# A change to a kernel

A Trainium2 kernel in raw Bass. Each change is traced through the code before it is run; then its result is given, and at the end why.

## The inputs

The reference program's inputs, by name, type and shape:

~~~text
x: float32 [3125, 64]
src: int32 [53125]
dst: int32 [53125]
edge_attr_3: float32 [53125, 3]
edge_weight: float32 [53125]
L1_gnn_eps: float32 [1]
L2_gnn_W_node: float32 [3, 64, 64]
L2_gnn_W_e1: float32 [3, 3, 64]
L2_gnn_b_e1: float32 [3, 64]
L2_gnn_W_e2: float32 [3, 64, 64]
L2_gnn_b_e2: float32 [3, 64]
L2_gnn_Wa1: float32 [3, 131, 64]
L2_gnn_ba1: float32 [3, 64]
L2_gnn_Wa2: float32 [3, 64, 1]
L2_gnn_ba2: float32 [3, 1]
L2_gnn_bias: float32 [3, 64]
L2_gnn_ln_g: float32 [3, 64]
L2_gnn_ln_b: float32 [3, 64]
L3_gnn_theta_forward: float32 [3, 64, 64]
L3_gnn_theta_backward: float32 [3, 64, 64]
~~~

## The kernel

This version passes the check below. Parts that the changes do not touch are left out, as marked.

~~~python
from contextlib import ExitStack, contextmanager
import concourse.bass as bass
from concourse import mybir
ALU = mybir.AluOpType
ACT = mybir.ActivationFunctionType
AX = mybir.AxisListType
F32 = mybir.dt.float32
BF16 = mybir.dt.bfloat16
I32 = mybir.dt.int32
U32 = mybir.dt.uint32
P = 128
D = 64
@contextmanager
def semaphore(nc, name):
    handle = nc.alloc_semaphore(name=name)
    yield handle
    nc.gpsimd.sem_clear(handle)
    nc.release_semaphore(handle)
def since(engine, sem, value):
    if not isinstance(value, int) or value > 0:
        engine.wait_ge(sem, value)
def rounds(engine, count, body, ahead=1):
    for i in range(ahead):
        body(i)
    with engine.Fori(ahead, count) as i:
        body(i)
# ... lines 27 to 30 left out
        self.blocks = -(-n_nodes // P)
# ... lines 32 to 39 left out
        tiles = n_edges // P + self.buckets
        self.tiles = -(-tiles // self.body) * self.body
        self.rec = 8
        self.dst_tiles = n_edges // P + self.blocks
        assert self.dst_tiles % self.body == 0
        self.split = 32
        self.split_used = 22
        self.ring = 5
        assert self.blocks % self.ring == 0
        self.hops = 10
        self.layers = 3
        self.keep = 0.9
# ... lines 52 to 54 left out
        self.div_mul, self.div_shift = 1311, 15
        assert all(q * self.div_mul >> self.div_shift == q // self.blocks for q in range(self.buckets + 1))
def edges_in(nc, g, S):
    R, NG, B = S.group_rows, S.groups, S.blocks
    with ExitStack() as ctx:
        sb = lambda name, shape, dt: ctx.enter_context(nc.sbuf_tensor(name, shape, dt))
        sem = lambda name: ctx.enter_context(semaphore(nc, name))
# ... lines 62 to 64 left out
        blk_i = [sb("src_blk_i", [R, NG * P], I32), sb("dst_blk_i", [R, NG * P], I32)]
# ... lines 66 to 71 left out
        turned = ctx.enter_context(nc.psum_tensor("turned", [P, 8, 512], F32))
        padded = sem("padded")
        s_in = sem("edges_landed")
        own = sem("split_steps")
        split = sem("rows_split")
# ... lines 77 to 80 left out
        block = ctx.enter_context(nc.Block())
        last = NG - 1
# ... lines 83 to 101 left out
        def _(pool):
            nc.gpsimd.memset(fill[:, :], -1.0).then_inc(filled, 1)
# ... lines 104 to 145 left out
        block = ctx.enter_context(nc.Block())
        @block.gpsimd
        def _(pool):
            nc.gpsimd.iota(g.iota_free[:, :], pattern=[[1, P]], base=0, channel_multiplier=0,
                           allow_small_or_imprecise_dtypes=True).then_inc(made, 1)
            nc.gpsimd.iota(g.iota_part[:, :], pattern=[[0, 1]], base=0, channel_multiplier=1,
                           allow_small_or_imprecise_dtypes=True).then_inc(made, 1)
# ... lines 153 to 160 left out
    B, T = S.blocks, S.in_tiles
# ... lines 162 to 164 left out
        sb = lambda name, shape, dt: ctx.enter_context(nc.sbuf_tensor(name, shape, dt))
        sem = lambda name: ctx.enter_context(semaphore(nc, name))
        dst_hot = sb("dst_hot", [P, T, B], BF16)
# ... lines 168 to 173 left out
        first = sb("first_tile", [B, B], F32)
        end = sb("end_tile", [B, B], F32)
# ... lines 176 to 184 left out
        hot = sem("one_hots")
        counted = sem("tiles_counted")
        copied = sem("counts_copied")
        own = sem("count_steps")
# ... lines 189 to 195 left out
        block = ctx.enter_context(nc.Block())
# ... lines 197 to 214 left out
            def step(ins):
                steps[0] += 1
                ins.then_inc(own, 1)
                dve.wait_ge(own, steps[0])
# ... lines 219 to 272 left out
def tile_tables(nc, g, S):
    B, NT, ND = S.blocks, S.tiles, S.dst_tiles
    NC = -(-(NT + 2) // P)
    with ExitStack() as ctx:
        sb = lambda name, shape, dt: ctx.enter_context(nc.sbuf_tensor(name, shape, dt))
        sem = lambda name: ctx.enter_context(semaphore(nc, name))
        firsts = sb("firsts", [P, B * B + 1], F32)
        le = sb("begun", [P, B * B + 1], F32)
        num = sb("tile_num", [P, NC], F32)
        cnt = sb("buckets_begun", [P, NC], F32)
        bucket = sb("bucket_row", [P, NC * P], F32)
        q_i = sb("q_i", [1, 2, NT], I32)
        d_firsts = sb("dst_firsts_sb", [1, B + 1], F32)
# ... lines 286 to 291 stand in the diff
        own = sem("table_steps")
        cnt_ready = sem("buckets_found")
        bucket_back = sem("bucket_row_landed")
        turned = sem("bucket_row_stored")
        block = ctx.enter_context(nc.Block())
        @block.gpsimd
        def _(pool):
            nc.gpsimd.iota(num[:, :], pattern=[[P, NC]], base=0, channel_multiplier=1,
                           allow_small_or_imprecise_dtypes=True).then_inc(numbered, 1)
            nc.gpsimd.iota(d_num[:, :], pattern=[[1, ND]], base=0, channel_multiplier=0,
                           allow_small_or_imprecise_dtypes=True).then_inc(numbered, 1)
        @block.sync
        def _(sp):
            sp.dma_start(firsts[:, :], g.first_tiles[:].unsqueeze(0).broadcast_to([P, B * B + 1])).then_inc(landed, 16)
            sp.dma_start(d_firsts[:, :], g.dst_firsts[:].unsqueeze(0)).then_inc(landed, 16)
# ... lines 307 to 309 left out
            sp.wait_ge(turned, 16)
            sp.dma_start(bucket[:, :], g.bucket_of[:].unsqueeze(0).broadcast_to([P, NC * P])).then_inc(bucket_back, 16)
        @block.vector
        def _(dve):
            steps = [0]
            def step(ins):
                steps[0] += 1
                ins.then_inc(own, 1)
                dve.wait_ge(own, steps[0])
            dve.wait_ge(landed, 32)
            dve.wait_ge(numbered, 2)
            for c in range(NC):
                ins = nc.vector.tensor_scalar(le[:, :], firsts[:, :], num[:, c:c + 1], 0.0, ALU.is_le, ALU.add,
                                              accum_out=cnt[:, c:c + 1])
# ... lines 324 to 329 stand in the diff
            step(nc.vector.tensor_scalar(g.dst_tab[:, :], d_cnt[:, :], -1.0, None, ALU.add))
            dve.wait_ge(bucket_back, 16)
            step(nc.vector.memset(g.same[:, :], 0.0))
# ... lines 333 to 340 left out
            tab = g.tab
# ... lines 342 to 351 left out
def slot_edges(nc, g, S):
    B, T, CH = S.blocks, S.in_tiles, S.rank_half
    C2 = 2 * CH
    NCH = T // C2
    with ExitStack() as ctx:
        sb = lambda name, shape, dt: ctx.enter_context(nc.sbuf_tensor(name, shape, dt))
        sem = lambda name: ctx.enter_context(semaphore(nc, name))
# ... lines 359 to 374 left out
        look_ps = ctx.enter_context(nc.psum_tensor("look_ps", [P, 4, 512], F32))
        shift_ps = ctx.enter_context(nc.psum_tensor("shift_ps", [P, 4, 512], F32))
        spread_free = sem("spread_free")
        landed = [sem("even_chunk_landed"), sem("odd_chunk_landed")]
# ... lines 379 to 381 left out
        own = sem("slot_steps")
# ... lines 383 to 386 left out
        block = ctx.enter_context(nc.Block())
        NS = 12
# ... lines 389 to 420 left out
                    def step(ins):
                        steps[0] += 1
                        ins.then_inc(own, 1)
                        dve.wait_ge(own, q * NS + steps[0])
# ... lines 425 to 483 left out
        landed = ctx.enter_context(semaphore(nc, "slots_landed"))
        block = ctx.enter_context(nc.Block())
        @block.sync
        def _(sp):
            sp.dma_start(g.recs[:, :, :].rearrange("p t f -> p (t f)"),
                         g.slots[:, :].rearrange("(p t) f -> p (t f)", p=P)).then_inc(landed, 16)
            sp.wait_ge(landed, 16)
# ... lines 491 to 506 left out
def numbers(nc, engine, ap, top):
    _, values = nc.values_load_multi_w_load_instructions(
        ap, engines=[engine], min_val=0, max_val=top,
        skip_runtime_bounds_check_because="stage 3 makes the row from counts of buckets, all of them in this range")
    return values
def build_matrices(nc, g, S):
    B, NT, U = S.blocks, S.tiles, S.body
    H = U // 2
    with ExitStack() as ctx:
# ... lines 516 to 530 stand in the diff
        rec_stage = sb("rec_stage", [P, C2, S.rec])
        index_stage = sb("index_stage", [P, C2], U32)
        copied = sem("records_staged")
        begun = sem("chunk_begun")
        block = ctx.enter_context(nc.Block())
        @block.gpsimd
        def _(pool):
# ... lines 538 to 582 stand in the diff
            top = (B + U - 1) * P
            with sp.Fori(0, NT // U) as i:
                for h in range(2):
                    blk_a, blk_b, row_c, row_w = (
                        numbers(nc, mybir.EngineType.SP, g.tab[0:1, f, bass.ds(i * U + h * H, H)], m)
                        for f, m in ((0, B), (1, B), (2, top), (3, top)))
# ... lines 589 to 598 stand in the diff
        landed = ctx.enter_context(semaphore(nc, "x_landed"))
        block = ctx.enter_context(nc.Block())
        full = (S.blocks - 1) * P
        @block.vector
        def _(dve):
            nc.vector.memset(g.x[:, S.blocks - 1, :], 0.0).then_inc(zero, 1)
        @block.sync
        def _(sp):
            sp.wait_ge(zero, 1)
            sp.dma_start(g.x[:, 0:S.blocks - 1, :], g.x_in[0:full, :].rearrange("(b p) d -> p b d", p=P)).then_inc(landed, 16)
            sp.dma_start(g.x[0:S.last_rows, S.blocks - 1, :], g.x_in[full:S.n, :]).then_inc(landed, 16)
            sp.wait_ge(landed, 32)
def spread(ap, n):
    return ap.unsqueeze(2).broadcast_to([ap.shape[0], ap.shape[1], n])
def degree_scales(nc, g, S):
    B = S.blocks
    with ExitStack() as ctx:
        sb = lambda name, shape, dt=F32: ctx.enter_context(nc.sbuf_tensor(name, shape, dt))
        sem = lambda name: ctx.enter_context(semaphore(nc, name))
        clipped = sb("clipped", [P, 3, B])
        root = sb("root", [P, 3, B])
        inv = sb("inverse_root", [P, 3, B])
# ... lines 621 to 626 stand in the diff
        def _(act):
            act.wait_ge(clip_ready, 1)
            nc.scalar.activation(root[:, :, :], clipped[:, :, :], ACT.Sqrt).then_inc(root_ready, 1)
        @block.vector
        def _(dve):
            steps = [0]
            def step(ins):
                steps[0] += 1
                ins.then_inc(own, 1)
                dve.wait_ge(own, steps[0])
# ... lines 637 to 643 left out
            clip.then_inc(clip_ready, 1)
            dve.wait_ge(root_ready, 1)
            step(nc.vector.reciprocal(inv[:, :, :], root[:, :, :]))
# ... lines 647 to 667 stand in the diff
        def _(sp):
            with sp.Fori(0, repeats) as r:
                for p in range(NP):
                    with sp.Fori(0, B // RING) as i:
                        for s in range(RING):
                            n = (r * NP + p) * B + i * RING + s
                            sp.wait_ge(free, n + 1)
# ... lines 675 to 680 stand in the diff
                    with pe.Fori(0, B // RING) as i:
                        for s in range(RING):
                            n = (r * NP + p) * B + i * RING + s
                            pe.wait_ge(landed[s], (r * NP + p) * (16 * B // RING) + i * 16 + 16)
                            pe.wait_ge(free, n + 1)
                            if s == 0:
                                pe.wait_ge(free, (r * NP + p) * B + RING)
# ... lines 688 to 726 stand in the diff
        sb = lambda n, shape, dt=F32: ctx.enter_context(nc.sbuf_tensor(f"{name}_{n}", shape, dt))
        sem = lambda n: ctx.enter_context(semaphore(nc, f"{name}_{n}"))
# ... lines 729 to 731 left out
        inv = sb("inv", [P, B])
        sq = sb("squares", [P, B, D])
        own = sem("steps")
        var_ready = sem("variance_ready")
        root_ready = sem("root_ready")
        block = ctx.enter_context(nc.Block())
        @block.scalar
        def _(act):
            act.wait_ge(var_ready, 1)
            nc.scalar.activation(root[:, :], var[:, :], ACT.Sqrt).then_inc(root_ready, 1)
        @block.vector
        def _(dve):
            steps = [0]
            def step(ins):
                steps[0] += 1
                ins.then_inc(own, 1)
                dve.wait_ge(own, steps[0])
# ... lines 749 to 761 left out
def first_layers(nc, g, S):
    B = S.blocks
# ... lines 764 to 779 stand in the diff
                sp.dma_start(eps1[:, :], g.eps1_in[:].unsqueeze(0).broadcast_to([P, 1])).then_inc(landed, 16)
            @block.vector
            def _(dve):
# ... lines 783 to 792 stand in the diff
    N = ND // G
    with ExitStack() as ctx:
        sb = lambda name, shape, dt=F32: ctx.enter_context(nc.sbuf_tensor(name, shape, dt))
        sem = lambda name: ctx.enter_context(semaphore(nc, name))
        recs = sb("dst_recs", [P, ND, R])
        left = sb("attr_left", [P, ND, 3])
        parts = sb("split_records", [P, ND, F], BF16)
# ... lines 800 to 805 left out
        ps = ctx.enter_context(nc.psum_tensor("records_ps", [P, 2, 512], F32))
        ps_b = ctx.enter_context(nc.psum_tensor("split_ps", [P, 2, 1024], BF16))
        landed = sem("dst_records_landed")
        own = sem("split_steps")
        copied = sem("records_copied")
        tr = sem("records_transposed")
        ready = sem("turned_ready")
        ready_b = sem("split_turned_ready")
        stored = [sem("even_turned_stored"), sem("odd_turned_stored")]
        block = ctx.enter_context(nc.Block())
# ... lines 816 to 833 left out
            def step(ins):
                steps[0] += 1
                ins.then_inc(own, 1)
                dve.wait_ge(own, steps[0])
# ... lines 838 to 876 left out
    B = S.blocks
    CH = [(c, min(4, B - c)) for c in range(0, B, 4)]
    with ExitStack() as ctx:
        sb = lambda name, shape, dt=F32: ctx.enter_context(nc.sbuf_tensor(f"l{l}_{name}", shape, dt))
        sem = lambda name: ctx.enter_context(semaphore(nc, f"l{l}_{name}"))
# ... lines 882 to 885 left out
        left = sb("left", [P, B, D])
# ... lines 887 to 890 left out
        ps = lambda name: ctx.enter_context(nc.psum_tensor(f"l{l}_{name}", [P, 2, 512], F32))
        t_ps, x_ps, n_ps = ps("turn_ps"), ps("hx_ps"), ps("table_ps")
        landed = sem("weights_landed")
        e1_landed = sem("edge_weights_landed")
        zeroed = sem("weights_zeroed")
        turned = sem("h_turned")
# ... lines 897 to 899 left out
        tab = sem("table_ready")
        tab_sb = sem("table_copied")
        tab_out = sem("table_stored")
        own = sem("node_steps")
        split_w = sem("edge_weights_split")
        placed = sem("edge_weights_placed")
        block = ctx.enter_context(nc.Block())
        @block.gpsimd
        def _(pool):
            nc.gpsimd.memset(g.w_edge[:, :], 0.0).then_inc(zeroed, 1)
# ... lines 910 to 964 left out
            def step(ins):
                steps[0] += 1
                ins.then_inc(own, 1)
                dve.wait_ge(own, steps[0])
# ... lines 969 to 997 left out
        def _(act):
            for c, (m0, k) in enumerate(CH):
                act.wait_ge(hx, c + 1)
                nc.scalar.copy(hx_t[:, m0 * P:(m0 + k) * P], x_ps[0:D, c % 2, 0:k * P]).then_inc(hx_sb, 1)
def edge_layer(nc, g, S, l):
    B, ND = S.blocks, S.dst_tiles
    H = 4
    K1 = S.split_used
    with ExitStack() as ctx:
        sb = lambda name, shape, dt=F32: ctx.enter_context(nc.sbuf_tensor(f"l{l}_{name}", shape, dt))
        sem = lambda name: ctx.enter_context(semaphore(nc, f"l{l}_{name}"))
        ps = lambda name, k: ctx.enter_context(nc.psum_tensor(f"l{l}_{name}", [P, k, 512], F32))
        split = sb("split", [K1, 2, H * P], BF16)
# ... lines 1011 to 1024 left out
        landed = [sem("even_rows_landed"), sem("odd_rows_landed")]
        gather_done = g.gather_done[l]
        indexed = sem("gather_index_ready")
        begun = sem("gather_begun")
# ... lines 1029 to 1034 left out
        weighed = sem("scores_weighed")
# ... lines 1036 to 1040 left out
        added = sem("sums_added")
        block = ctx.enter_context(nc.Block())
# ... lines 1043 to 1052 left out
            def pair(i):
                half(i * 2, 0)
                half(i * 2 + 1, 1)
# ... lines 1056 to 1141 left out
            def pair(i):
                relu(i * 2 + 2, 0)
                message(i * 2 + 1, 1)
                relu(i * 2 + 3, 1)
                message(i * 2 + 2, 0)
# ... lines 1147 to 1198 left out
        sem = lambda name: ctx.enter_context(semaphore(nc, f"l{l}_{name}"))
        back_ps = ctx.enter_context(nc.psum_tensor(f"l{l}_back_ps", [P, 4, 512], F32))
        turned = sem("sums_turned")
        block = ctx.enter_context(nc.Block())
        @block.tensor
        def _(pe):
            for m in range(B):
                nc.tensor.transpose(back_ps[:, m // 8, m % 8 * D:(m % 8 + 1) * D], g.sums_t[:, m, :], g.ident[0:D, 0:D]).then_inc(turned, 1)
        @block.vector
        def _(dve):
            for k in range(-(-B // 8)):
                m0, m1 = k * 8, min(B, k * 8 + 8)
                dve.wait_ge(turned, m1)
                nc.vector.tensor_copy(g.sums[:, m0:m1, :].rearrange("p b d -> p (b d)"), back_ps[:, k, 0:(m1 - m0) * D])
def attention_layers(nc, g, S):
    B, NT = S.blocks, S.tiles
    every = lambda row: row[:, :].unsqueeze(1).broadcast_to([P, B, D])
    with ExitStack() as ctx:
        sb = lambda name, shape, dt=F32: ctx.enter_context(nc.sbuf_tensor(name, shape, dt))
# ... lines 1218 to 1223 left out
        g.sums_t = sb("sums_turned", [D, B + 1, P])
        g.sums = sb("sums", [P, B, D])
# ... lines 1226 to 1235 left out
            def _(dve):
                nc.vector.tensor_copy(g.h[:, :, :], g.x[:, :, :])
                nc.vector.tensor_copy(g.select[:, :], g.ident[0:S.split_used, 0:1].broadcast_to([S.split_used, P]))
# ... lines 1239 to 1253 left out
def last_layer(nc, g, S):
    B = S.blocks
    K = 3
    with ExitStack() as ctx:
        sb = lambda name, shape, dt=F32: ctx.enter_context(nc.sbuf_tensor(name, shape, dt))
        w_inv2 = sb("w_inv_squared", [P, B])
        scaled = [sb("scaled_even", [P, B, D]), sb("scaled_odd", [P, B, D])]
        hop = [g.x] + [sb(f"hop_{k}", [P, B, D]) for k in (1, 2, 3)]
        with nc.Block() as block:
            @block.vector
            def _(dve):
                nc.vector.tensor_tensor(w_inv2[:, :], g.w_inv[:, :], g.w_inv[:, :], ALU.mult)
                nc.vector.tensor_tensor(scaled[0][:, :, :], g.x[:, :, :], spread(g.w_inv[:, :], D), ALU.mult)
        def finish(p, m, product):
            nc.vector.tensor_scalar(node(hop[p + 1], m), product, node_scale(g.w_inv, m), None, ALU.mult)
            return nc.vector.tensor_scalar(node(scaled[1 - p % 2], m), product, node_scale(w_inv2, m), None, ALU.mult)
        sweeps(nc, g, S, "normed", g.weights, 1, [(scaled[p % 2], scaled[1 - p % 2]) for p in range(K)], finish)
        with ExitStack() as ctx2:
# ... lines 1272 to 1275 left out
            t_ps = ctx2.enter_context(nc.psum_tensor("hop_turn_ps", [P, 2, 512], F32))
            o_ps = ctx2.enter_context(nc.psum_tensor("theta_ps", [P, 2, 512], F32))
# ... lines 1278 to 1281 left out
            def _(sp):
                for w, src in ((0, g.theta_f), (1, g.theta_b)):
                    sp.dma_start(theta[:, w, :, :], src[:, :, :].rearrange("k i o -> i k o")).then_inc(landed, 16)
# ... lines 1285 to 1313 left out
            def _(dve):
                for m in range(B):
                    dve.wait_ge(done, m + 1)
                    nc.vector.tensor_tensor(z[:, m, :], o_ps[:, m % 2, 0:D], g.x[:, m, :], ALU.add).then_inc(read, 1)
        layer_norm(nc, g, S, "norm3", scaled[0], g.x)
def store_features(nc, g, S):
    full = (S.blocks - 1) * P
    with semaphore(nc, "out_stored") as stored, nc.Block() as block:
        @block.sync
        def _(sp):
            sp.dma_start(g.out[0:full, :].rearrange("(b p) d -> p b d", p=P), g.x[:, 0:S.blocks - 1, :]).then_inc(stored, 16)
            sp.dma_start(g.out[full:S.n, :], g.x[0:S.last_rows, S.blocks - 1, :]).then_inc(stored, 16)
            sp.wait_ge(stored, 32)
class Arrays:
    pass
def graph_network(nc, x, src, dst, edge_attr_3, edge_weight, L1_gnn_eps, L2_gnn_W_node, L2_gnn_W_e1, L2_gnn_b_e1,
# ... lines 1330 to 1339 left out
    S = Shapes(x.shape[0], src.shape[0])
    B, T, NT = S.blocks, S.in_tiles, S.tiles
# ... lines 1342 to 1346 left out
    g.counts = dram("counts", [(B + S.body) * P, (B + 1) * P])
    g.weights = dram("weights", [(B + S.body) * P, (B + 1) * P])
# ... lines 1349 to 1354 left out
    with ExitStack() as ctx:
        sb = lambda name, shape, dt=F32: ctx.enter_context(nc.sbuf_tensor(name, shape, dt))
        g.ident = sb("ident", [P, P])
        g.iota_free = sb("iota_free", [P, P])
        g.iota_part = sb("iota_part", [P, 1])
# ... lines 1360 to 1369 stand in the diff
            g.rec = sb1("rec", [P, T, S.rec])
            g.src_blk = sb1("src_blk", [P, T])
# ... lines 1372 to 1375 left out
            with ExitStack() as ctx2:
                g.src_hot = ctx2.enter_context(nc.sbuf_tensor("src_hot", [P, T, B], BF16))
                g.start = ctx2.enter_context(nc.sbuf_tensor("start", [B, T + 1, B], F32))
# ... lines 1379 to 1388 stand in the diff
        first_layers(nc, g, S)
        attention_layers(nc, g, S)
# ... lines 1391 to 1395 left out
def kernel(**inputs):
# ... lines 1397 to 1405 left out
    shape = inputs["x"].shape
# ... lines 1407 to 1410 left out
~~~

## The check

Each version is built for the chip and then run in the instruction-level simulator with its race detector on. The run must end, and the outputs must be finite and agree with the reference within bounds. A version can fail by a data race, a semaphore race, a deadlock, NaN or inf, wrong values, a read of memory that it has not written, or a refusal by the build. The simulator fills memory that was never written with NaN and refuses most reads of bytes that still belong to an earlier tile. The race detector takes semaphore waits and drains, with what follows from them, as order. Queue order serves between TensorE's matmuls and transposes, except in the row-tile case below; on another engine it does not order a compute instruction's write after an earlier compute instruction's read, whatever the distance. It also counts as data races, when nothing orders them, two engines on one PSUM bank and 32-partition quadrant, reads included; two matmuls from different row tiles of one tiling mode into one bank and quadrant; and two Pool instructions in which different Q7 cores both read or both write the same 16 partitions, the cores being counted from each operand's start partition. A wait on an engine's compute instruction covers its earlier compute instructions. Most reads of SBUF or PSUM bytes last written under another tensor's name are refused, padding included.

## Change 1, to the kernel above

~~~diff
--- before.py
+++ after.py
@@ -286,6 +286,7 @@
         d_num = sb("dst_tile_num", [1, ND], F32)
         d_begun = sb("dst_begun", [1, ND, B + 1], F32)
         d_cnt = sb("dst_cnt", [1, ND], F32)
+        blk_i = sb("tile_blk_i", [P, 2, NC], I32)
         q_f = sb("q_f", [1, 6, NT], F32)
         landed = sem("firsts_landed")
         numbered = sem("tiles_numbered")
@@ -324,6 +325,13 @@
                 if c < NC - 1:
                     step(ins)
             ins.then_inc(cnt_ready, 1)
+            dve.wait_ge(cnt_ready, 1)
+            src_blk, dst_blk = g.tile_blk[:, 0, :], g.tile_blk[:, 1, :]
+            step(nc.vector.tensor_scalar(src_blk, cnt[:, :], -1.0, None, ALU.add))
+            step(nc.vector.tensor_scalar(blk_i[:, 0, :], src_blk, float(S.div_mul), None, ALU.mult))
+            step(nc.vector.tensor_scalar(blk_i[:, 1, :], blk_i[:, 0, :], S.div_shift, None, ALU.arith_shift_right))
+            step(nc.vector.tensor_copy(dst_blk, blk_i[:, 1, :]))
+            step(nc.vector.scalar_tensor_tensor(out=src_blk, in0=dst_blk, scalar=-float(B), in1=src_blk, op0=ALU.mult, op1=ALU.add))
             step(nc.vector.tensor_tensor(d_begun[:, :, :], d_firsts[:, :].unsqueeze(1).broadcast_to([1, ND, B + 1]),
                                          d_num[:, :].unsqueeze(2).broadcast_to([1, ND, B + 1]), ALU.is_le))
             step(nc.vector.tensor_reduce(d_cnt[:, :], d_begun[:, :, :], AX.X, ALU.add))
@@ -516,15 +524,15 @@
         sb = lambda name, shape, dt=F32: ctx.enter_context(nc.sbuf_tensor(name, shape, dt))
         sem = lambda name: ctx.enter_context(semaphore(nc, name))
         src_hot = sb("src_hot_e", [P, U, P])
-        dst_hot = sb("dst_hot_e", [P, U, P])
-        wsrc_hot = sb("wsrc_hot_e", [P, U, P])
-        one_w = sb("weight_and_one", [P, U, 2])
-        done = sb("block_done", [P, U, 2 * P])
+        dst_hot = sb("dst_hot_e", [P, U, P + 2])
+        wsrc_hot = sb("wsrc_hot_e", [P, U, P + 1])
+        done = sb("block_done", [P, U, 2, P])
         ps = ctx.enter_context(nc.psum_tensor("block_ps", [P, U, 512], F32))
         hot = sem("hots_ready")
+        weighed = sem("weights_on_hot")
         mult = sem("blocks_multiplied")
         ready = sem("blocks_ready")
-        degs = sem("degrees_added")
+        summed = sem("sums_taken")
         zero = sem("sums_zeroed")
         out = [sem(f"block_out_{s}") for s in range(U)]
         C2 = 2 * S.rank_half
@@ -538,45 +546,77 @@
             send_by_dst(nc, g, S, pool, C2, rec_stage, index_stage, g.sent, copied, begun)
         @block.vector
         def _(dve):
-            nc.vector.memset(done[:, U - 1, :], 0.0).then_inc(zero, 1)
-            nc.vector.memset(g.deg[:, :, :], 0.0).then_inc(zero, 1)
+            nc.vector.memset(done[:, U - 1, :, :], 0.0).then_inc(zero, 1)
+            nc.vector.memset(wsrc_hot[:, :, P:P + 1], 1.0).then_inc(zero, 1)
             dve.wait_ge(zero, 2)
+            def make(i, h):
+                four = slice(h * H, (h + 1) * H)
+                tiles = bass.ds(i * U + h * H, H)
+                rec = lambda f: g.recs[:, tiles, f].unsqueeze(2).broadcast_to([P, H, P])
+                io = g.iota_free[:, :].unsqueeze(1).broadcast_to([P, H, P])
+                since(dve, mult, (i - 1) * U + h * H + H)
+                nc.vector.tensor_tensor(src_hot[:, four, :], io, rec(0), ALU.is_equal).then_inc(hot, 1)
+                nc.vector.tensor_tensor(dst_hot[:, four, 0:P], io, rec(1), ALU.is_equal).then_inc(hot, 1)
+                nc.vector.tensor_copy(dst_hot[:, four, P:P + 2], g.recs[:, tiles, 2:4]).then_inc(hot, 1)
+            def take(i, h):
+                for k in range(H):
+                    s = h * H + k
+                    n = i * U + s
+                    dve.wait_ge(mult, n + 1)
+                    since(dve, out[s], i * 32)
+                    since(dve, ready, n)
+                    both = ps[:, s, :].rearrange("p (t c) -> p t c", t=2)[:, :, 0:P]
+                    nc.vector.scalar_tensor_tensor(out=done[:, s, :, :], in0=done[:, (s - 1) % U, :, :],
+                                                   scalar=g.same[:, bass.ds(n, 1)], in1=both,
+                                                   op0=ALU.mult, op1=ALU.add).then_inc(ready, 1)
+            make(0, 0)
+            def eight(i):
+                make(i, 1)
+                take(i, 0)
+                make(i + 1, 0)
+                take(i, 1)
+            eight(0)
+            with dve.Fori(1, NT // U - 1) as i:
+                eight(i)
+            make(NT // U - 1, 1)
+            take(NT // U - 1, 0)
+            take(NT // U - 1, 1)
+        @block.scalar
+        def _(act):
+            def weigh(i, h):
+                act.wait_ge(hot, i * 6 + h * 3 + 1)
+                for k in range(H):
+                    s = h * H + k
+                    nc.scalar.activation(wsrc_hot[:, s, 0:P], src_hot[:, s, :], ACT.Copy,
+                                         scale=g.recs[:, bass.ds(i * U + s, 1), 2]).then_inc(weighed, 1)
+            def take_sums(i, h):
+                act.wait_ge(ready, i * U + h * H + H)
+                tiles = bass.ds(i * U + h * H, H)
+                four = slice(h * H, (h + 1) * H)
+                nc.scalar.copy(g.sums[:, 0:2, tiles], ps[:, four, P:P + 2].rearrange("p n c -> p c n")).then_inc(summed, 1)
+                nc.scalar.copy(g.sums[:, 2, tiles], ps[:, four, 3 * P]).then_inc(summed, 1)
+            def eight(i):
+                weigh(i, 0)
+                if not isinstance(i, int) or i > 0:
+                    take_sums(i - 1, 1)
+                weigh(i, 1)
+                take_sums(i, 0)
+            rounds(act, NT // U, eight)
+            take_sums(NT // U - 1, 1)
+        @block.tensor
+        def _(pe):
+            pe.wait_ge(zero, 2)
             def eight(i):
                 for h in range(2):
-                    blk_a = numbers(nc, mybir.EngineType.DVE, g.tab[0:1, 0, bass.ds(i * U + h * H, H)], B)
-                    blk_b = numbers(nc, mybir.EngineType.DVE, g.tab[0:1, 1, bass.ds(i * U + h * H, H)], B)
-                    since(dve, mult, i * U)
-                    for k in range(H):
-                        s = h * H + k
-                        rec = lambda f: g.recs[:, bass.ds(i * U + s, 1), f]
-                        nc.vector.tensor_scalar(src_hot[:, s, :], g.iota_free[:, :], rec(0), None, ALU.is_equal).then_inc(hot, 1)
-                        nc.vector.tensor_scalar(dst_hot[:, s, :], g.iota_free[:, :], rec(1), None, ALU.is_equal).then_inc(hot, 1)
-                        nc.vector.tensor_scalar(wsrc_hot[:, s, :], g.iota_free[:, :], rec(0), rec(2), ALU.is_equal, ALU.mult).then_inc(hot, 1)
-                        nc.vector.tensor_copy(one_w[:, s, :], g.recs[:, bass.ds(i * U + s, 1), 2:4]).then_inc(hot, 1)
-                    for k in range(H):
-                        s = h * H + k
+                    pe.wait_ge(hot, i * 6 + h * 3 + 3)
+                    since(pe, ready, (i - 1) * U + h * H + H)
+                    since(pe, summed, (i - 1) * 4 + h * 2 + 2)
+                    for s in range(h * H, (h + 1) * H):
                         n = i * U + s
-                        dve.wait_ge(mult, n + 1)
-                        since(dve, out[s], i * 32)
-                        since(dve, ready, n)
-                        since(dve, degs, 2 * n)
-                        nc.vector.scalar_tensor_tensor(out=done[:, s, :], in0=done[:, (s - 1) % U, :], scalar=g.same[:, bass.ds(n, 1)],
-                                                       in1=ps[:, s, 0:2 * P], op0=ALU.mult, op1=ALU.add).then_inc(ready, 1)
-                        for blk, c0, c1 in ((blk_a[k], 0, 2), (blk_b[k], 2, 3)):
-                            d = g.deg[:, bass.ds(blk, 1), c0:c1].rearrange("p o c -> p (o c)")
-                            nc.vector.tensor_tensor(d, d, ps[:, s, 2 * P + c0:2 * P + c1], ALU.add).then_inc(degs, 1)
-            rounds(dve, NT // U, eight)
-        @block.tensor
-        def _(pe):
-            def eight(i):
-                for s in range(U):
-                    n = i * U + s
-                    pe.wait_ge(hot, 4 * n + 4)
-                    since(pe, degs, i * 2 * U)
-                    nc.tensor.matmul(ps[:, s, 0:P], src_hot[:, s, :], dst_hot[:, s, :], start=True, stop=True)
-                    nc.tensor.matmul(ps[:, s, 2 * P:2 * P + 2], src_hot[:, s, :], one_w[:, s, :], start=True, stop=True)
-                    nc.tensor.matmul(ps[:, s, P:2 * P], dst_hot[:, s, :], wsrc_hot[:, s, :], start=True, stop=True)
-                    nc.tensor.matmul(ps[:, s, 2 * P + 2:2 * P + 3], dst_hot[:, s, :], one_w[:, s, 1:2], start=True, stop=True).then_inc(mult, 1)
+                        nc.tensor.matmul(ps[:, s, 0:P + 2], src_hot[:, s, :], dst_hot[:, s, :], start=True, stop=True)
+                        pe.wait_ge(weighed, n + 1)
+                        nc.tensor.matmul(ps[:, s, 2 * P:3 * P + 1], dst_hot[:, s, 0:P], wsrc_hot[:, s, :],
+                                         start=True, stop=True).then_inc(mult, 1)
             rounds(pe, NT // U, eight)
         @block.sync
         def _(sp):
@@ -589,10 +629,51 @@
                     for k in range(H):
                         s = h * H + k
                         sp.wait_ge(ready, i * U + s + 1)
-                        sp.dma_start(g.counts[bass.ds(row_c[k], P), bass.ds(blk_a[k] * P, P)], done[:, s, 0:P]).then_inc(out[s], 16)
-                        sp.dma_start(g.weights[bass.ds(row_w[k], P), bass.ds(blk_b[k] * P, P)], done[:, s, P:2 * P]).then_inc(out[s], 16)
+                        sp.dma_start(g.counts[bass.ds(row_c[k], P), bass.ds(blk_a[k] * P, P)], done[:, s, 0, :]).then_inc(out[s], 16)
+                        sp.dma_start(g.weights[bass.ds(row_w[k], P), bass.ds(blk_b[k] * P, P)], done[:, s, 1, :]).then_inc(out[s], 16)
             for s in range(U):
                 sp.wait_ge(out[s], 32 * (NT // U))
+def degrees(nc, g, S):
+    B, NT = S.blocks, S.tiles
+    NC = -(-NT // P)
+    with ExitStack() as ctx:
+        sb = lambda name, shape, dt=F32: ctx.enter_context(nc.sbuf_tensor(name, shape, dt))
+        sem = lambda name: ctx.enter_context(semaphore(nc, name))
+        hots = sb("tile_blk_hot", [P, 2, NC, B])
+        by_tile = sb("sums_by_tile", [P, NC, 3, P])
+        turn_ps = ctx.enter_context(nc.psum_tensor("sums_ps", [P, 4, 512], F32))
+        deg_ps = ctx.enter_context(nc.psum_tensor("degrees_ps", [P, 3, 512], F32))
+        turned = sem("sums_turned")
+        kept = sem("sums_kept")
+        added = sem("degrees_added")
+        tiles = lambda c: min(P, NT - c * P)
+        block = ctx.enter_context(nc.Block())
+        @block.tensor
+        def _(pe):
+            for c in range(NC):
+                n = tiles(c)
+                since(pe, kept, c - 3)
+                for k in range(3):
+                    mm = nc.tensor.transpose(turn_ps[0:n, c % 4, k * P:(k + 1) * P], g.sums[:, k, c * P:c * P + n], g.ident[:, :])
+                mm.then_inc(turned, 1)
+            pe.wait_ge(kept, NC + 1)
+            for k, end in ((0, 0), (1, 0), (2, 1)):
+                for c in range(NC):
+                    n = tiles(c)
+                    mm = nc.tensor.matmul(deg_ps[:, k, 0:B], by_tile[0:n, c, k, :], hots[0:n, end, c, :],
+                                          start=(c == 0), stop=(c == NC - 1))
+            mm.then_inc(added, 1)
+        @block.vector
+        def _(dve):
+            for c in range(NC):
+                dve.wait_ge(turned, c + 1)
+                n = tiles(c)
+                nc.vector.tensor_copy(by_tile[0:n, c, :, :].rearrange("p k n -> p (k n)"), turn_ps[0:n, c % 4, 0:3 * P]).then_inc(kept, 1)
+            nc.vector.tensor_tensor(hots[:, :, :, :], g.tile_blk[:, :, 0:NC].unsqueeze(3).broadcast_to([P, 2, NC, B]),
+                                    g.iota_free[:, 0:B].unsqueeze(1).unsqueeze(1).broadcast_to([P, 2, NC, B]),
+                                    ALU.is_equal).then_inc(kept, 1)
+            dve.wait_ge(added, 1)
+            nc.vector.tensor_copy(g.deg[:, :, :].rearrange("p b k -> p k b"), deg_ps[:, :, 0:B])
 def load_features(nc, g, S):
     with ExitStack() as ctx:
         zero = ctx.enter_context(semaphore(nc, "x_zeroed"))
@@ -621,6 +702,10 @@
         there = sb("has_weight", [P, B])
         own = sem("scale_steps")
         clip_ready = sem("clipped_ready")
+        most = sb("most_of_place", [P, 1])
+        most_ps = ctx.enter_context(nc.psum_tensor("most_ps", [P, 512], F32))
+        most_ready = sem("most_ready")
+        most_turned = sem("most_turned")
         root_ready = sem("roots_ready")
         block = ctx.enter_context(nc.Block())
         @block.scalar
@@ -647,21 +732,33 @@
             step(nc.vector.tensor_tensor(g.w_inv[:, :], inv[:, 2, :], there[:, :], ALU.mult))
             step(nc.vector.tensor_scalar(g.hop_last[:, :], inv[:, 1, :], S.keep, None, ALU.mult))
             step(nc.vector.tensor_tensor(g.hop[:, :], g.hop_last[:, :], inv[:, 0, :], ALU.mult))
-            step(nc.vector.tensor_scalar(g.rest_last[:, :, :], g.x[:, :, :], 1.0 - S.keep, None, ALU.mult))
-            step(nc.vector.tensor_tensor(g.rest[:, :, :], g.rest_last[:, :, :], spread(inv[:, 0, :], D), ALU.mult))
-            step(nc.vector.tensor_tensor(g.hs[0][:, :, :], g.x[:, :, :], spread(inv[:, 0, :], D), ALU.mult))
+            step(nc.vector.tensor_tensor(g.hs[:, :, :], g.x[:, :, :], spread(inv[:, 0, :], D), ALU.mult))
+            step(nc.vector.tensor_scalar(g.rest[:, :, :], g.hs[:, :, :], 1.0 - S.keep, None, ALU.mult))
+            nc.vector.tensor_reduce(most[:, :], g.deg[:, 0:B, 1], AX.X, ALU.max).then_inc(most_ready, 1)
+            dve.wait_ge(most_turned, 1)
+            step(nc.vector.tensor_reduce(g.most[:, :], most_ps[0:1, 0:P], AX.X, ALU.max))
+        @block.tensor
+        def _(pe):
+            pe.wait_ge(most_ready, 1)
+            nc.tensor.transpose(most_ps[0:1, 0:P], most[:, :], g.ident[:, :]).then_inc(most_turned, 1)
 def sweeps(nc, g, S, name, matrix, repeats, places, finish, clear_diagonal=False):
     B = S.blocks
     RING = S.ring
     with ExitStack() as ctx:
         sem = lambda n: ctx.enter_context(semaphore(nc, f"{name}_{n}"))
         rows = ctx.enter_context(nc.sbuf_tensor(f"{name}_rows", [P, RING, B * P], F32))
-        ps = ctx.enter_context(nc.psum_tensor(f"{name}_ps", [P, RING, 512], F32))
+        prod = ctx.enter_context(nc.sbuf_tensor(f"{name}_product", [D, RING, P], F32))
+        prod_ps = ctx.enter_context(nc.psum_tensor(f"{name}_product_ps", [P, 4, 512], F32))
+        back_ps = ctx.enter_context(nc.psum_tensor(f"{name}_back_ps", [P, 4, 512], F32))
+        prod_at = lambda s: prod_ps[0:D, s // 2, s % 2 * 256:s % 2 * 256 + P]
+        back_at = lambda s: back_ps[:, s // 2, s % 2 * 256:s % 2 * 256 + D]
         landed = [sem(f"row_landed_{s}") for s in range(RING)]
         free = sem("row_free")
         cleared = sem("diagonal_cleared")
         summed = sem("product_summed")
-        own = sem("sweep_steps")
+        copied = sem("product_copied")
+        turned = sem("product_turned")
+        begun = sem("turn_begun")
         block = ctx.enter_context(nc.Block())
         NP = len(places)
         @block.sync
@@ -675,6 +772,10 @@
                             sp.dma_start(rows[:, s, :], matrix[bass.ds((i * RING + s) * P, P), 0:B * P]).then_inc(landed[s], 16)
         @block.tensor
         def _(pe):
+            def turn(n, s):
+                pe.wait_ge(copied, n + 1)
+                pe.sem_inc(begun, 1)
+                nc.tensor.transpose(back_at(s), prod[:, s, :], g.ident[0:D, 0:D]).then_inc(turned, 1)
             with pe.Fori(0, repeats) as r:
                 for p in range(NP):
                     h = places[p][0]
@@ -688,39 +789,197 @@
                             if clear_diagonal:
                                 pe.wait_ge(cleared, n + 1)
                             for k in range(B):
-                                mm = nc.tensor.matmul(ps[:, s, 0:D], rows[:, s, k * P:(k + 1) * P], h[:, k, :],
+                                mm = nc.tensor.matmul(prod_at(s), h[:, k, :], rows[:, s, k * P:(k + 1) * P],
                                                       start=(k == 0), stop=(k == B - 1))
                             mm.then_inc(summed, 1)
+                            if s:
+                                turn(n - 1, s - 1)
+                        turn(n, s)
+        @block.scalar
+        def _(act):
+            with act.Fori(0, repeats * NP * B // RING) as i:
+                for s in range(RING):
+                    act.wait_ge(summed, i * RING + s + 1)
+                    nc.scalar.copy(prod[:, s, :], prod_at(s)).then_inc(copied, 1)
         @block.vector
         def _(dve):
             dve.sem_inc(free, RING)
             with dve.Fori(0, repeats) as r:
                 for p in range(NP):
                     with dve.Fori(0, B // RING) as i:
-                        for s in range(RING):
-                            n = (r * NP + p) * B + i * RING + s
+                        def clear(s):
                             if clear_diagonal:
                                 dve.wait_ge(landed[s], (r * NP + p) * (16 * B // RING) + i * 16 + 16)
                                 own_block = rows[:, s, bass.ds((i * RING + s) * P, P)]
                                 nc.vector.tensor_tensor(own_block, own_block, g.off_diagonal[:, :], ALU.mult).then_inc(cleared, 1)
-                            dve.wait_ge(summed, n + 1)
-                            finish(p, i * RING + s, ps[:, s, 0:D]).then_inc(free, 1)
+                        clear(0)
+                        for s in range(RING):
+                            n = (r * NP + p) * B + i * RING + s
+                            if s + 1 < RING:
+                                clear(s + 1)
+                            dve.wait_ge(turned, n + 1)
+                            finish(p, i * RING + s, back_at(s)).then_inc(free, 1)
 def node(ap, m):
     return ap[:, bass.ds(m, 1), :].rearrange("p o d -> p (o d)")
 def node_scale(ap, m):
     return ap[:, bass.ds(m, 1)]
+def hops_from_dram(nc, g, S):
+    with ExitStack() as ctx:
+        other = ctx.enter_context(nc.sbuf_tensor("hs_other", [P, S.blocks, D], F32))
+        rest_last = ctx.enter_context(nc.sbuf_tensor("rest_last", [P, S.blocks, D], F32))
+        hs = [g.hs, other]
+        with nc.Block() as block:
+            @block.vector
+            def _(dve):
+                nc.vector.tensor_scalar(rest_last[:, :, :], g.x[:, :, :], 1.0 - S.keep, None, ALU.mult)
+        def even_odd(p, m, product):
+            return nc.vector.scalar_tensor_tensor(out=node(hs[1 - p], m), in0=product, scalar=node_scale(g.hop, m),
+                                                  in1=node(g.rest, m), op0=ALU.mult, op1=ALU.add)
+        def last(p, m, product):
+            if p == 0:
+                return even_odd(p, m, product)
+            return nc.vector.scalar_tensor_tensor(out=node(g.hs, m), in0=product, scalar=node_scale(g.hop_last, m),
+                                                  in1=node(rest_last, m), op0=ALU.mult, op1=ALU.add)
+        pairs = [(hs[0], hs[1]), (hs[1], hs[0])]
+        sweeps(nc, g, S, "hop", g.counts, S.hops // 2 - 1, pairs, even_odd)
+        sweeps(nc, g, S, "lasthop", g.counts, 1, pairs, last)
+def hops_on_chip(nc, g, S):
+    B, G = S.blocks, S.ring
+    NG = B // G
+    with ExitStack() as ctx:
+        counts = ctx.enter_context(nc.sbuf_tensor("counts_on_chip", [P, B, B * P], BF16))
+        half = B * P // 2
+        with ExitStack() as ctx2:
+            stage = ctx2.enter_context(nc.sbuf_tensor("counts_stage", [P, 2, B * P], F32))
+            landed = [ctx2.enter_context(semaphore(nc, f"counts_landed_{s}")) for s in range(2)]
+            by_act = ctx2.enter_context(semaphore(nc, "left_half_converted"))
+            by_dve = ctx2.enter_context(semaphore(nc, "right_half_converted"))
+            block = ctx2.enter_context(nc.Block())
+            @block.sync
+            def _(sp):
+                for m in range(B):
+                    since(sp, by_act, m - 1)
+                    since(sp, by_dve, m - 1)
+                    sp.dma_start(stage[:, m % 2, :], g.counts[m * P:(m + 1) * P, 0:B * P]).then_inc(landed[m % 2], 16)
+            @block.scalar
+            def _(act):
+                for m in range(B):
+                    act.wait_ge(landed[m % 2], m // 2 * 16 + 16)
+                    nc.scalar.copy(counts[:, m, 0:half], stage[:, m % 2, 0:half]).then_inc(by_act, 1)
+            @block.vector
+            def _(dve):
+                for m in range(B):
+                    dve.wait_ge(landed[m % 2], m // 2 * 16 + 16)
+                    nc.vector.tensor_copy(counts[:, m, half:], stage[:, m % 2, half:]).then_inc(by_dve, 1)
+        sb = lambda n, shape, dt=F32: ctx.enter_context(nc.sbuf_tensor(n, shape, dt))
+        sem = lambda n: ctx.enter_context(semaphore(nc, n))
+        parts = [sb("parts_even", [P, B, 3, D], BF16), sb("parts_odd", [P, B, 3, D], BF16)]
+        total = sb("hop_total", [P, G, D])
+        left = sb("hop_left", [P, G, D])
+        rest = sb("hop_rest", [P, G, D])
+        ps = ctx.enter_context(nc.psum_tensor("hop_ps", [P, 8 * 512], F32))
+        summed = sem("block_summed")
+        read = sem("group_read")
+        h_done = sem("group_split")
+        own = sem("hop_steps")
+        first = sem("first_split_steps")
+        block = ctx.enter_context(nc.Block())
+        def place(m):
+            return bass.ds(m * 256, 3 * D)
+        @block.tensor
+        def _(pe):
+            def pair(r):
+                for p in range(2):
+                    w = r * 2 + p
+                    for q in range(NG):
+                        n = w * NG + q
+                        with pe.Fori(0, G) as m:
+                            since(pe, read, n - 1)
+                            for k in range(B):
+                                if q == 0 and k % G == 0:
+                                    pe.wait_ge(h_done, n + k // G + 1)
+                                mm = nc.tensor.matmul(ps[:, place(m + (p + q) % 2 * 8)],
+                                                      counts[:, bass.ds(m + q * G, 1), k * P:(k + 1) * P].rearrange("p o c -> p (o c)"),
+                                                      parts[p][:, k, :, :].rearrange("p t d -> p (t d)"),
+                                                      start=(k == 0), stop=(k == B - 1))
+                            mm.then_inc(summed, 1)
+            rounds(pe, S.hops // 2 - 1, pair)
+            pair(S.hops // 2 - 1)
+        @block.vector
+        def _(dve):
+            NS = 6
+            def split(value, to, step):
+                step(nc.vector.tensor_copy(to[:, :, 0, :], value))
+                step(nc.vector.tensor_tensor(left[:, :, :], value, to[:, :, 0, :], ALU.subtract))
+                step(nc.vector.tensor_copy(to[:, :, 1, :], left[:, :, :]))
+                step(nc.vector.tensor_tensor(left[:, :, :], left[:, :, :], to[:, :, 1, :], ALU.subtract))
+                nc.vector.tensor_copy(to[:, :, 2, :], left[:, :, :]).then_inc(h_done, 1)
+            steps = [0]
+            def first_step(ins):
+                steps[0] += 1
+                ins.then_inc(first, 1)
+                dve.wait_ge(first, steps[0])
+            for q in range(NG):
+                since(dve, h_done, q)
+                split(g.hs[:, q * G:(q + 1) * G, :], parts[0][:, q * G:(q + 1) * G, :, :], first_step)
+            def group(w, p, q, last=False):
+                n = w * NG + q
+                steps[0] = 0
+                def step(ins):
+                    steps[0] += 1
+                    ins.then_inc(own, 1)
+                    before = (S.hops - 1) * NG * NS + q * 2 if last else n * NS
+                    dve.wait_ge(own, before + steps[0])
+                blocks = slice(q * G, (q + 1) * G)
+                dve.wait_ge(h_done, n + NG)
+                dve.wait_ge(summed, n * G + G)
+                places = ps[:, (p + q) % 2 * 2048:(p + q) % 2 * 2048 + G * 256].rearrange("p (m c) -> p m c", c=256)
+                nc.vector.tensor_reduce(total[:, :, :], places[:, :, 0:3 * D].rearrange("p m (t d) -> p m d t", d=D),
+                                        AX.X, ALU.add).then_inc(read, 1)
+                dve.wait_ge(read, n + 1)
+                scale = g.hop_last if last else g.hop
+                step(nc.vector.tensor_tensor(total[:, :, :], total[:, :, :], spread(scale[:, blocks], D), ALU.mult))
+                if last:
+                    step(nc.vector.tensor_scalar(rest[:, :, :], g.x[:, blocks, :], 1.0 - S.keep, None, ALU.mult))
+                    nc.vector.tensor_tensor(g.hs[:, blocks, :], total[:, :, :], rest[:, :, :], ALU.add).then_inc(h_done, 1)
+                    return
+                step(nc.vector.tensor_tensor(total[:, :, :], total[:, :, :], g.rest[:, blocks, :], ALU.add))
+                split(total[:, :, :], parts[1 - p][:, blocks, :, :], step)
+            def sweep(w, p, last=False):
+                for q in range(NG):
+                    group(w, p, q, last)
+            def pair(r):
+                sweep(r * 2, 0)
+                sweep(r * 2 + 1, 1)
+            rounds(dve, S.hops // 2 - 1, pair)
+            sweep(S.hops - 2, 0)
+            sweep(S.hops - 1, 1, last=True)
+def enter_branch(nc):
+    with semaphore(nc, "branch_entered") as entered, nc.Block() as block:
+        @block.sync
+        def _(sp):
+            sp.sem_inc(entered, 1)
+        @block.tensor
+        def _(pe):
+            pe.sem_inc(entered, 1)
+        @block.scalar
+        def _(act):
+            act.sem_inc(entered, 1)
+        @block.vector
+        def _(dve):
+            dve.sem_inc(entered, 1)
+        @block.gpsimd
+        def _(pool):
+            pool.sem_inc(entered, 1)
 def hops(nc, g, S):
-    def even_odd(p, m, product):
-        return nc.vector.scalar_tensor_tensor(out=node(g.hs[1 - p], m), in0=product, scalar=node_scale(g.hop, m),
-                                              in1=node(g.rest, m), op0=ALU.mult, op1=ALU.add)
-    def last(p, m, product):
-        if p == 0:
-            return even_odd(p, m, product)
-        return nc.vector.scalar_tensor_tensor(out=node(g.hs[0], m), in0=product, scalar=node_scale(g.hop_last, m),
-                                              in1=node(g.rest_last, m), op0=ALU.mult, op1=ALU.add)
-    pairs = [(g.hs[0], g.hs[1]), (g.hs[1], g.hs[0])]
-    sweeps(nc, g, S, "hop", g.counts, S.hops // 2 - 1, pairs, even_odd)
-    sweeps(nc, g, S, "lasthop", g.counts, 1, pairs, last)
+    most = nc.values_load(g.most[0:1, 0:1], min_val=0, max_val=S.e,
+                          skip_runtime_bounds_check_because="a count of edges")
+    with nc.If(most > 256):
+        enter_branch(nc)
+        hops_from_dram(nc, g, S)
+    with nc.Else():
+        enter_branch(nc)
+        hops_on_chip(nc, g, S)
 def layer_norm(nc, g, S, name, z_in, out, before=None, after=None):
     B = S.blocks
     with ExitStack() as ctx:
@@ -764,16 +1023,16 @@
     with ExitStack() as ctx:
         sb = lambda name, shape, dt=F32: ctx.enter_context(nc.sbuf_tensor(name, shape, dt))
         g.rest = sb("rest", [P, B, D])
-        g.rest_last = sb("rest_last", [P, B, D])
-        g.hs = [sb("hs_even", [P, B, D]), sb("hs_odd", [P, B, D])]
+        g.hs = sb("hs", [P, B, D])
         g.hop = sb("hop", [P, B])
         g.hop_last = sb("hop_last", [P, B])
+        g.most = sb("most", [1, 1], I32)
         eps1 = sb("one_plus_eps", [P, 1])
         degree_scales(nc, g, S)
         hops(nc, g, S)
         def add_x(step):
-            step(nc.vector.tensor_tensor(g.hs[0][:, :, :], g.hs[0][:, :, :], g.x[:, :, :], ALU.add))
-        layer_norm(nc, g, S, "norm0", g.hs[0], g.x, add_x)
+            step(nc.vector.tensor_tensor(g.hs[:, :, :], g.hs[:, :, :], g.x[:, :, :], ALU.add))
+        layer_norm(nc, g, S, "norm0", g.hs, g.x, add_x)
         with semaphore(nc, "eps_landed") as landed, nc.Block() as block:
             @block.sync
             def _(sp):
@@ -783,10 +1042,10 @@
                 dve.wait_ge(landed, 16)
                 nc.vector.tensor_scalar(eps1[:, :], eps1[:, :], 1.0, None, ALU.add)
         def neighbours(p, m, product):
-            return nc.vector.scalar_tensor_tensor(out=node(g.hs[0], m), in0=node(g.x, m), scalar=eps1[:, 0:1],
+            return nc.vector.scalar_tensor_tensor(out=node(g.hs, m), in0=node(g.x, m), scalar=eps1[:, 0:1],
                                                   in1=product, op0=ALU.mult, op1=ALU.add)
-        sweeps(nc, g, S, "weighted", g.weights, 1, [(g.x, g.hs[0])], neighbours, clear_diagonal=True)
-        layer_norm(nc, g, S, "norm1", g.hs[0], g.x, add_x)
+        sweeps(nc, g, S, "weighted", g.weights, 1, [(g.x, g.hs)], neighbours, clear_diagonal=True)
+        layer_norm(nc, g, S, "norm1", g.hs, g.x, add_x)
 def split_slots(nc, g, S):
     ND, R, F = S.dst_tiles, S.rec, S.split
     G = 4
@@ -1360,10 +1619,8 @@
         g.earlier = sb("earlier", [P, P])
         g.before = sb("before", [P, P])
         g.off_diagonal = sb("off_diagonal", [P, P])
-        g.same = sb("same_bucket", [P, NT + 1])
-        g.tab = sb("tab", [1, 4, NT], I32)
         g.dst_tab = sb("dst_tab", [1, S.dst_tiles], I32)
-        g.deg = sb("degrees", [P, B + 1, 3])
+        g.deg = sb("degrees", [P, B, 3])
         constants(nc, g, S)
         with ExitStack() as ctx1:
             sb1 = lambda name, shape, dt=F32: ctx1.enter_context(nc.sbuf_tensor(name, shape, dt))
@@ -1379,10 +1636,15 @@
                 g.shift = ctx2.enter_context(nc.sbuf_tensor("shift", [B, B], F32))
                 count_buckets(nc, g, S)
                 slot_edges(nc, g, S)
+            g.same = sb1("same_bucket", [P, NT + 1])
+            g.tab = sb1("tab", [1, 4, NT], I32)
+            g.tile_blk = sb1("tile_blk", [P, 2, -(-(NT + 2) // P)])
+            g.sums = sb1("tile_sums", [P, 3, NT])
             tile_tables(nc, g, S)
             g.recs = sb1("recs", [P, NT, S.rec])
             load_slots(nc, g, S)
             build_matrices(nc, g, S)
+            degrees(nc, g, S)
         g.x = sb("x", [P, B, D])
         g.w_inv = sb("w_inv", [P, B])
         load_features(nc, g, S)
~~~

### Trace

Step 1. Hunks in order.
- `tile_tables`: adds `blk_i` and five DVE steps writing `g.tile_blk`.
- `build_matrices` buffers: `dst_hot` is P+2 wide, `wsrc_hot` P+1, `done` is [P,U,2,P]; semaphores `weighed` and `summed` replace `degs`.
- `build_matrices` bodies: DVE makes and takes, ACT weighs and copies sums, PE does two matmuls per tile.
- SP stores use `done[:, s, 0|1, :]`.
- New `degrees`: 4 + 3 PSUM banks; semaphores `turned`, `kept`, `added`.
- `degree_scales`: `most`, `most_ps`; `g.rest` and `g.hs` are computed differently.
- `sweeps`: the product is turned round; `prod_ps` and `back_ps` have 4 banks each, there is an ACT stage, and semaphores `copied`, `turned`, `begun`.
- New `hops_from_dram`, `hops_on_chip`, `enter_branch`; `hops` branches on `most`.
- `first_layers`: single `g.hs`, `g.most` I32.
- `graph_network`: `g.same` and `g.tab` move into `ctx1`, where `g.tile_blk` and `g.sums` are new; `g.deg` loses a block.

Step 2. `tile_tables`. `div_mul, div_shift = 1311, 15` with the assert gives B = 25. Is the last `cnt` column ready? `ins.then_inc(cnt_ready, 1)` followed by `dve.wait_ge(cnt_ready, 1)` covers it and all earlier columns. Each later instruction goes through `step`, which waits. The largest product, 625 * 1311 = 819375, is below 2^24, so fp32 is exact. For q = 37: 48507 >> 15 = 1, then -25 + 37 = 12. The in-place `src_blk` uses an identical access pattern. These values hold.

Step 3. `build_matrices`, with U taken as 8 from the one-bank-per-tile `ps`, H = 4. First trip: `make(0,0)` has a wait of -4, skipped, and raises `hot` to 3. PE waits 0*6+0+3 = 3. ACT waits 1 and weighs four; PE waits `weighed` n+1 before the second matmul. `make(1,0)` waits `mult` 0*8+4 = 4, and that matmul followed the weighing, so overwriting `src_hot` is safe against both ACT and PE. `pe.wait_ge(zero, 2)` covers the ones column.

PSUM there: tile s owns bank s. DVE reads it after `mult`; ACT reads P:P+2 and 3*P after `ready` counts all four tiles of the half. PE returns to a bank only after `ready` (i-1)*8+h*4+4 and `summed` (i-1)*4+h*2+2. For i = 1, h = 0 these are 4 and 2; both precede the write. The second `start=True` in a bank clears bits, not data. Last trip: `make(NT//U-1, 1)` and both takes, then ACT `take_sums(last, 1)`. No cycle: ACT weighs a half before it needs DVE's take of that half.

Step 4. `degrees`. Does PE overwrite a bank in use? Chunk c uses bank c % 4 and waits `kept` c-3, so chunk 4 waits for copy 0 (kept 1). `kept` NC+1 also covers `hots`. The three accumulations sit in three banks. DVE reads after `added`. All columns of `g.sums` were written by ACT, two copies per half. The padding bucket 625 gives dst 25, matching no column, and src 0; whether its records contribute zero rests on left-out lines.

Step 5. `hops_on_chip` space in bytes per partition. `counts_on_chip` 25*3200*2 = 160000, `counts_stage` 2*3200*4 = 25600, five P-wide constants 2560, x, rest and hs 19200, `deg` 300, small rows about 310, and `dst_tab` 4*ND. That is 207970 + 4*ND against about 212,800. ND is at most T + 25. Earlier `dst_hot`, `src_hot`, `start` and `rec` coexist at 50T + 50T + 100T + 32T, so T is below 918 and 4*ND below 3776. The total is at most about 211750, so it fits. After `ctx2` closes, `parts` (19200) and three 1280s replace 25600, which is smaller.

Step 6. `hops_on_chip` banks. `place(m)` is m*256, 192 wide: group parity 0 uses banks 0 to 2, parity 1 banks 4 to 6. NG = 5 is odd, so n = w*5+q has the parity of p+q, across sweeps too (n = 4 has parity 0, n = 5 has parity 1). PE waits `read` n-1, so the half's earlier reader (n-2) is done. `parts[1-p]` is rewritten after `summed` n*5+5, which covers the previous sweep. `own` counts 6 per group except in the last sweep: multiply, add, four in `split`. For exactness, counts to 256 are exact in bf16 and `most > 256` takes the other branch. This path holds.

Step 7. `sweeps`, PSUM addresses. `prod_at = lambda s: prod_ps[0:D, s // 2, s % 2 * 256:s % 2 * 256 + P]`. With RING = 5: s = 0 and 1 in bank 0, s = 2 and 3 in bank 1, s = 4 in bank 2. `back_at` pairs the same way. Can two engines be in one bank? The old `ps` gave each s its own bank.

First trip, r = p = i = 0. PE at s = 0 waits `landed[0]` 16, `free` 1 and `free` 5 (DVE adds 5 at the start), runs 25 matmuls into bank 0 columns 0-127 on partitions 0-63, and raises `summed` to 1. With s = 0 there is no `turn`. At s = 1 it waits `landed[1]` 16 and `free` 2, already met by the 5, and in the `clear_diagonal` sweep `cleared` 2. It then writes bank 0 columns 256-383 on partitions 0-63.

ACT waits `summed` 1 and runs `nc.scalar.copy(prod[:, s, :], prod_at(s))`, reading bank 0, partitions 0-63. PE's first wait on `copied` is in `turn(0, 0)`, after the s = 1 matmuls. Does `cleared` 2 bring ACT in? DVE's `clear(0)` and `clear(1)` both come before its wait on `turned`, so no. Nothing orders ACT's read of bank 0 against PE's s = 1 write.

The Trainium skill's PSUM page states that a TensorE write and a ScalarE read in one bank and quadrant collide, even on disjoint columns. The check counts exactly that pair.

Step 8. Does the order appear by another chain? `begun` is incremented by PE and waited on by nobody. For s = 2, PE first runs `turn(0,0)`, waiting `copied` 1, so only neighbours within a pair are exposed; s = 0/1 and s = 2/3 are such neighbours. In a middle trip, n = 5 and 6: `free` 10 at s = 0 lets s = 1 through again, and the pair repeats. All lines of PE's body are printed, so no hidden wait remains.

The same fault stands in `back_ps`: `turn(1, 1)` writes bank 0 after `copied` 2, while DVE's `finish` on `back_at(0)`, released by `turned` 1, may be reading bank 0. PE does not wait for `free` 6 there.

Step 9. Reach. Whichever branch `hops` takes, `sweeps(nc, g, S, "weighted", ...)` and `"normed"` always run. Waits otherwise balance: `turn(n, s)` after the ring's last s completes five turns, and DVE's `free` follows `turned`.

Step 10. Weighing. Steps 2 to 6 show sound values, space and order. How the builder treats semaphores and blocks inside `nc.If` cannot be seen, and the Trainium skill does not say. The unordered ScalarE read and TensorE write of bank 0, with its VectorE twin, exist on every schedule and come first as a PSUM bank conflict. The forecast is a data race in `sweeps`.

Verdict before the run: it fails with a data race (chance of passing: 5 in 100).

### Result

The version failed with a data race.

~~~text
PsumBankConflict: PSUM bank conflict (core 0): Activation READ(weighted_product_ps) and the earlier PE WRITE(weighted_product_ps) both use PSUM bank 0, partitions 0-31, and nothing orders them: the earlier instruction is PE instruction #9706 and engine Activation is only synchronized with PE instructions through #9696.
Prior Instruction I-11766 :  PE Matmult out=[dt.float32@weighted_product_ps_set+256:[[2048, 64], [1, 128]]] in=[dt.float32@weighted_rows_set+4352:[[16000, 128], [1, 128]], dt.float32@x_set+576:[[1600, 128], [1, 64]]] start_tensor_calc=False stop_tensor_calc=False tile_size=(128, 64) tile_position=(0, 0) 
Current Instruction I-11903 : ACT TensorCopy wait:S[weighted_product_summed]>=R[Activation_tmp_11900] out=[dt.float32@weighted_product_set:[[640, 64], [1, 128]]] in=[dt.float32@weighted_product_ps_set:[[2048, 64], [1, 128]]]  update:S[weighted_product_copied]++1
~~~

## Trying a fix

Step 7 found this: Activation reads `weighted_product_ps` at s = 0 while PE instruction I-11766 writes offset +256, s = 1, in bank 0. Step 8 names the `back_ps` twin. Consecutive products need different banks, and five turned results need five; the eight banks suffice as three plus five.

~~~diff
--- before.py
+++ after.py
@@ -749,8 +749,8 @@
         rows = ctx.enter_context(nc.sbuf_tensor(f"{name}_rows", [P, RING, B * P], F32))
         prod = ctx.enter_context(nc.sbuf_tensor(f"{name}_product", [D, RING, P], F32))
-        prod_ps = ctx.enter_context(nc.psum_tensor(f"{name}_product_ps", [P, 4, 512], F32))
-        back_ps = ctx.enter_context(nc.psum_tensor(f"{name}_back_ps", [P, 4, 512], F32))
-        prod_at = lambda s: prod_ps[0:D, s // 2, s % 2 * 256:s % 2 * 256 + P]
-        back_at = lambda s: back_ps[:, s // 2, s % 2 * 256:s % 2 * 256 + D]
+        prod_ps = ctx.enter_context(nc.psum_tensor(f"{name}_product_ps", [P, 3, 512], F32))
+        back_ps = ctx.enter_context(nc.psum_tensor(f"{name}_back_ps", [P, RING, 512], F32))
+        prod_at = lambda s: prod_ps[0:D, s % 3, 0:P]
+        back_at = lambda s: back_ps[:, s, 0:D]
         landed = [sem(f"row_landed_{s}") for s in range(RING)]
         free = sem("row_free")
~~~

Before product n is written, `turn(n - 2)` has waited for `copied` n - 1, so only copy n - 1 can be open, in another bank. Across trips, `turn(n, s)` closes the last copy. A `back_ps` bank returns five products later, behind `free`. The total stays at eight banks. The remaining risk is a later fault, in `normed` or in the values, that the first one hid. Chance of passing: 88 in 100.

The patched version passed the check.

The pass confirms that the reported ACT and PE conflict is gone in `weighted`; nothing ran on a chip. The patch cures it by placement: it adds no wait, drops no overlap and keeps the turned product. The `back_ps` half had no message of its own and was not tested alone. "five turned results need five" holds for the printed waits of a sweep without `clear_diagonal`; a further wait on `free` would let fewer serve.

## Why change 1 failed

The deciding rule is on the Trainium skill's PSUM page: two engines on one bank and quadrant collide, even on disjoint columns. The check counts it too. Before the change `ps` had one bank per s, and a bank came back only after DVE's `finish` and the wait on `free`. A chip would be harmed wherever the read and the write overlap in time: the page gives `PSUM_COLLISION` and wrong data for such reads.

The trace in hindsight. Step 7 decided it. One detail of step 8 is false: "free 10 at s = 0". The extra wait `(r * NP + p) * B + RING` has no `i`, so at n = 5 it is still 5; PE waits for `free` 6 at s = 0 and 7 at s = 1. Neither orders the copy of n = 5, so the finding stands.

Step 8's second fault, in `back_ps`, is real only in sweeps without `clear_diagonal`, such as `normed`, and the first run did not report it. In `weighted`, PE waits for `cleared` 3 before the s = 2 matmuls. DVE raises that in `clear(2)`, after `finish` of s = 0, so `turn(1, 1)` is ordered there, which step 8 missed. The patched version removes the fault with a `back_ps` bank for each s.

The naming of `weighted` fits step 9. It also suggests that `hops` took its on-chip branch, since the sweeps of `hops_from_dram` have the same pair and would have come earlier. Beyond the build, the pass then says nothing of that branch's sweeps.

Step 3 took U as 8, step 5 took ND as T + 25, and step 4 left padding records to unseen lines; the pass supports their conclusions under the check.

To carry over. When a change packs several ring places into one PSUM bank and the same 32-partition quadrant, check that one engine's access to a place is ordered against any other engine's access to the places beside it, reads included; disjoint columns do not help.
